# A change to a kernel

A Trainium2 kernel in raw Bass for eight cores. Each change is traced through the code before it is run; then its result is given, and at the end why.

## The inputs

From the reference program:

~~~python
kernel_name = 'mk_hybrid_d1_jaxref_r8_df8f11'
~~~

The reference program's inputs, by name, type and shape, before any split over the cores:

~~~text
L0_attn_a_x: float32 [4, 1024, 128]
L0_attn_a_w_qkv: float32 [128, 384]
L0_attn_a_w_out: float32 [128, 128]
L0_attn_a_b_out: float32 [128]
L0_attn_a_gamma: float32 [128]
L0_attn_a_beta: float32 [128]
L0_attn_b_norm_w: float32 [128]
L0_attn_b_skip_w: float32 [256, 128]
L0_attn_b_in_w: float32 [256, 128]
L0_attn_b_conv_w: float32 [256, 1, 4]
L0_attn_b_conv_b: float32 [256]
L0_attn_b_wd1: float32 [64, 256]
L0_attn_b_wd2: float32 [256, 64]
L0_attn_b_wd2_b: float32 [256]
L0_attn_b_wb: float32 [16, 256]
L0_attn_b_wc: float32 [16, 256]
L0_attn_b_A_log: float32 [256, 16]
L0_attn_b_W_D: float32 [256]
L0_attn_b_out_w: float32 [128, 256]
L0_ffn_w_router: float32 [128, 8]
L0_ffn_fc1_w: float32 [8, 128, 256]
L0_ffn_fc2_w: float32 [8, 128, 128]
L0_ffn_gate_w: float32 [128, 256]
L0_ffn_up_w: float32 [128, 256]
L0_ffn_down_w: float32 [256, 128]
~~~

## The kernel

This version passes the check below. Parts that the changes do not touch are left out, as marked.

~~~python
from contextlib import ExitStack
import concourse.bass as bass
from concourse import mybir
F32 = mybir.dt.float32
F32R = mybir.dt.float32r
BF16 = mybir.dt.bfloat16
ALU = mybir.AluOpType
ACT = mybir.ActivationFunctionType
AX_X = mybir.AxisListType.X
CORES = 8
BATCHES, S, D = 4, 1024, 128
P = 128
TB = S // P
HALF = S // 2
HALVES = S // HALF
CT = HALF // P
H, HD = 16, 8
HG = 4
GROUPS = H // HG
STRIP = P // HG
TERMS = STRIP // HD
E, TOPK, I = 8, 2, 128
NE = E + 2
PARTS = 3
ME, MN, MR, MC = 256, 16, 64, 4
MT = ME // P
UNITS = MN * MT
LOW = MR + 2 * MN
# ... lines 29 to 31 left out
VW = HD + 1
# ... lines 33 to 42 left out
class Tokens:
    def __init__(self, nc, ctx, name):
        sb = lambda n, s: ctx.enter_context(nc.sbuf_tensor(f"{name}_{n}", s, F32))
        sem = lambda n: ctx.enter_context(nc.semaphore(f"{name}_{n}"))
# ... lines 47 to 50 left out
    def take(self, dve, tiles, src):
# ... lines 52 to 58 left out
        dve.tensor_scalar(self.var_eps[:, r], self.moments[:, r, 1], LN_EPS, None, ALU.add).then_inc(self.var_ready, 1)
# ... lines 60 to 68 left out
RING = 3
WARM_START = 8
W_RING = 6
# ... lines 72 to 86 left out
    for (which, half), m in zip(COMPACT, COMPACT_AT):
# ... lines 88 to 95 left out
def attention(nc, k, a, ff):
    with ExitStack() as ctx:
        sb = lambda n, s, d=F32: ctx.enter_context(nc.sbuf_tensor("att_" + n, s, d))
        pb = lambda n, w: ctx.enter_context(nc.psum_tensor("att_" + n, [P, w], F32))
        sem = lambda n: ctx.enter_context(nc.semaphore("att_" + n))
# ... lines 101 to 104 left out
        xn, xnT = k.xn, sb("xnT", [P, S])
# ... lines 106 to 112 left out
        oT = sb("oT", [P, 2, HALF])
        den, inv_den = sb("den", [P, CT, HG]), sb("inv_den", [P, CT, HG])
        scores = [pb(f"scores{j}", 2 * HALF) for j in range(RING)]
        psO, psM = pb("psO", HALF), pb("psM", HALF)
# ... lines 117 to 119 left out
        projected, high_ready, first_split = sem("projected"), sem("high_ready"), sem("first_split")
# ... lines 121 to 124 left out
        o_copied, o_turned, o_steps, o_done = sem("o_copied"), sem("o_turned"), sem("o_steps"), sem("o_done")
        block = ctx.enter_context(nc.Block())
        ff.psX = ff.psY = psM
# ... lines 128 to 140 left out
        def wait_split(eng, which, g, half):
            if (which, g, half) in projects:
                eng.wait_ge(first_split, projects.index((which, g, half)) + 1)
            else:
                eng.wait_ge(strips_loaded[COMPACT.index((which, half))], 16)
        @block.sync
        def _(sp):
            for h in range(HALVES):
                src = a["x"][halves[h]].rearrange("(t p) d -> p t d", p=P)
                sp.dma_start(k.x[:, tiles[h][0]:tiles[h][-1] + 1], src).then_inc(k.x_loaded[h], 16)
            sp.wait_ge(weights_loaded, 4 * 16)
            for dst, name in ((k.b_out, "b_out"), (k.gamma, "gamma"), (k.beta, "beta"), (k.before, "before")):
                sp.dma_start(dst[:, :], a[name].broadcast_to([P, a[name].shape[1]])).then_inc(k.consts_loaded, 16)
            k.load_ffn_weights(sp)
            for n, (which, half) in enumerate(COMPACT):
                cols = halves[half]
                for part, ready in enumerate((compact_high, compact_low)):
                    sp.wait_ge(ready, n + 1)
                    for term in STRIP_TERMS[which][part]:
                        sp.dma_start(strip_rows[which][:, term, :, cols], two_terms[:, n, part].bitcast(F32)).then_inc(strips_stored, 16)
                sp.wait_ge(strips_stored, (n + 1) * TERMS * 16)
                first, last = STRIP_GROUPS[n]
                src = strip_rows[which][first * HG:last * HG, :, :, cols].rearrange("(g j) t c s -> (j t c) g s", j=HG)
                sp.dma_start(qk[which][:, first:last, cols].bitcast(F32), src).then_inc(strips_loaded[n], 16)
            k.load_ssm_weights(sp)
        @block.gpsimd
        def _(pool):
# ... lines 168 to 172 left out
            def split_weight(n):
# ... lines 174 to 176 left out
                pool.tensor_tensor(w_low, wide, w_high.bitcast(F32), ALU.subtract).then_inc(k.w_low_ready, 1)
            def spread_parts():
                pool.wait_ge(k.ident_loaded, 16)
                pool.tensor_copy(k.ident_b[:, :], k.ident[:, :]).then_inc(k.spread_ready, 1)
                pool.wait_ge(k.consts_loaded, k.consts_total)
                pool.tensor_copy(k.spread[:, :, :], k.part_rows[:, :].unsqueeze(2).broadcast_to([P, E, P])).then_inc(k.spread_ready, 1)
# ... lines 183 to 189 left out
            pool.tensor_tensor(k.xn[:, :, :], xn[:, :, :], over(k.b_out), ALU.add).then_inc(k.xn_kept, 1)
            pool.tensor_tensor(k.x[:, :, :], k.x[:, :, :], over(k.beta), ALU.add).then_inc(k.beta_added, 1)
# ... lines 192 to 196 left out
            for t in range(MC):
                pool.tensor_tensor(k.conv_w[:, t], k.in_w[:, :], k.conv_w[:, t], ALU.mult).then_inc(k.made_ready, 1)
            pool.tensor_tensor(k.w_d_diag[:, :, :], k.ident[:, :].unsqueeze(1).broadcast_to([P, MT, P]),
                               k.w_d[:, :].unsqueeze(2).broadcast_to([P, MT, P]), ALU.mult).then_inc(k.w_d_ready, 1)
            pool.wait_ge(k.exp_a, 1)
            pool.tensor_scalar(k.neg_a[:, :, :], k.neg_a[:, :, :], -1.0, 1.0, ALU.mult, ALU.mult).then_inc(k.neg_a_ready, 1)
# ... lines 203 to 206 left out
        def _(act):
            act.dma_start(k.ident[:, :], a["ident"]).then_inc(k.ident_loaded, 16)
            act.dma_start(k.minus_half[:, :], a["minus_half"]).then_inc(k.half_loaded, 16)
            for dst, name in ((low_rows[:, :], "low_rows"), (w_qk["k"][:, :, :], "w_k"), (w_qk["q"][:, :, :], "w_q"), (w_v[:, :], "w_v")):
                act.dma_start(dst, a[name]).then_inc(weights_loaded, 16)
            def v_out(h):
# ... lines 213 to 215 left out
                act.copy(out, v_place[h].rearrange("p (t h d) -> p t h d", t=CT, d=HD)).then_inc(v_ready, 1)
# ... lines 217 to 222 left out
            def o_out(b):
                act.wait_ge(valued, (b + 1) * TB)
                if b >= 2:
                    act.wait_ge(o_turned, b - 1)
                act.copy(oT[:, b % 2], psO[:, :]).then_inc(o_copied, 1)
            for h in range(HALVES):
                act.wait_ge(xn_turned, h + 1)
                act.copy(xnT[:, halves[h]], scores[0][:, halves[h]]).then_inc(xnT_ready, 1)
            def high_out(n, made):
# ... lines 232 to 234 left out
                act.copy(high[:, n % 2], project_place(n)).then_inc(high_ready, 1)
# ... lines 236 to 239 left out
            for m in range(STEPS + 1):
# ... lines 241 to 251 left out
                if kind == "compact":
                    n = COMPACT.index(tuple(what))
                    act.wait_ge(projected, projected_by(m - 1))
                    act.copy(two_terms[:, n, 0], psM[:, :]).then_inc(compact_high, 1)
# ... lines 256 to 261 left out
        def _(dve):
# ... lines 263 to 274 left out
            def split(n):
                which, g, half = projects[n]
                low = 2 + low_of[which]
                dve.wait_ge(high_ready, n + 1)
                dve.scalar_tensor_tensor(out=qk[which][:, g, halves[half]], in0=high[:, n % 2].bitcast(F32),
                                         scalar=low_rows[:, low:low + 1], in1=project_place(n),
                                         op0=ALU.mult, op1=ALU.add).then_inc(first_split, 1)
            for n in range(len(FIRST)):
                split(n)
            def relu(u):
# ... lines 285 to 287 left out
                dve.tensor_scalar(w[:, u % W_RING], scores[u % RING][:, :].rearrange("p (h q) -> p h q", h=2), SCALE, 0.0,
                                  ALU.mult, ALU.max).then_inc(dve_relu, 1)
            step = Chain(o_steps)
            def normalise(b):
                t = psM[:, :].rearrange("p (t h c) -> p t h c", t=CT, h=HG)
                dve.wait_ge(o_turned, b + 1)
# ... lines 294 to 297 left out
                half, g = b // GROUPS, b % GROUPS
                out = k.heads[:, half * CT:(half + 1) * CT, g * HG * HD:(g + 1) * HG * HD].rearrange("p t (h d) -> p t h d", d=HD)
                dve.tensor_tensor(out, t[:, :, :, 0:HD], inv_den[:, :, :].unsqueeze(3).broadcast_to([P, CT, HG, HD]),
                                  ALU.mult).then_inc(o_done, 1)
            for m in range(STEPS + 1):
# ... lines 303 to 310 left out
                if kind == "compact":
                    n = COMPACT.index(tuple(what))
                    dve.wait_ge(compact_high, n + 1)
                    dve.tensor_tensor(two_terms[:, n, 1], psM[:, :], two_terms[:, n, 0].bitcast(F32), ALU.subtract).then_inc(compact_low, 1)
# ... lines 315 to 319 left out
        def _(pe):
            def project(which, g, half, out):
                return pe.matmul(out, w_qk[which][:, g], xnT[:, halves[half]], start=True, stop=True)
            def project_heads(which, half):
                pe.wait_ge(ones_set, 3)
                return pe.matmul(psM[:, :], w_heads[which][:, :], xnT[:, halves[half]], start=True, stop=True)
            def project_v(h):
                for j in range(CT):
                    mm = pe.matmul(v_place[h][:, j * P:(j + 1) * P], xnT[:, (h * CT + j) * P:(h * CT + j + 1) * P], w_v[:, :], start=True, stop=True)
                mm.then_inc(v_projected, 1)
            pe.wait_ge(ones_set, 1)
            ones = v_in[:, 0:CT, 0:P]
            for _ in range(WARM_START):
                pe.matmul(psO[:, :], ones[:, 0], ones, start=True, stop=True)
            pe.wait_ge(k.ident_loaded, 16)
            for h in range(HALVES):
                pe.wait_ge(xn_ready, (h + 1) * CT)
                for t in tiles[h]:
                    mm = pe.transpose(scores[0][:, t * P:(t + 1) * P], xn[:, t], k.ident[:, :])
                mm.then_inc(xn_turned, 1)
            pe.wait_ge(weights_loaded, 4 * 16)
            for n, (which, g, half) in enumerate(FIRST):
                pe.wait_ge(xnT_ready, half + 1)
                project(which, g, half, first_place[n]).then_inc(projected, 1)
            for h in range(HALVES):
                project_v(h)
            def score(m):
                half, g, kt = m // (GROUPS * TB), m // TB % GROUPS, m % TB
                wait_split(pe, "q", g, half)
                wait_split(pe, "k", g, kt // CT)
                for pair in range(2):
# ... lines 351 to 359 left out
                    for j in range(2):
                        r = slice((2 * pair + j) * STRIP, (2 * pair + j + 1) * STRIP)
                        mm = pe.matmul(scores[u % RING][:, j * HALF:(j + 1) * HALF], qk["k"][r, g, kt * P:(kt + 1) * P],
                                       qk["q"][r, g, halves[half]], start=True, stop=True)
                    mm.then_inc(scored, 1)
            def values(m):
                g, kt, b = m // TB % GROUPS, m % TB, m // TB
                if kt == 0:
                    pe.wait_ge(v_ready, HALVES)
                    if b:
                        pe.wait_ge(o_copied, b)
                wait_relu(pe, 2 * m)
                wait_relu(pe, 2 * m + 1)
                for j in range(HG):
                    mm = pe.matmul(psO[j * STRIP:(j + 1) * STRIP, :], v_in[:, kt, (g * HG + j) * VW:(g * HG + j) * VW + STRIP], w[:, (2 * m + j // 2) % W_RING, j % 2],
                                   start=(kt == 0), stop=(kt == TB - 1))
                mm.then_inc(valued, 1)
            def turn(b):
                pe.wait_ge(o_copied, b + 1)
                for t in range(CT):
                    mm = pe.transpose(psM[:, t * P:(t + 1) * P], oT[:, b % 2, t * P:(t + 1) * P], k.ident[:, :])
                mm.then_inc(o_turned, 1)
# ... lines 382 to 410 left out
ORDER = tuple(range(E, NE)) + tuple(range(E))
SHARED = NE - E
WARM, WARM_LOW = 18, 7
RING_H = 3
# ... lines 415 to 417 left out
class Experts:
    def __init__(self, nc, k, ctx, name, first_tile, chunks, after_attention):
        sb = lambda n, s, d=F32: ctx.enter_context(nc.sbuf_tensor(name + "_" + n, s, d))
        sem = lambda n: ctx.enter_context(nc.semaphore(name + "_" + n))
        self.nc, self.k, self.name, self.first_tile, self.chunks, self.after_attention = nc, k, name, first_tile, chunks, after_attention
        self.in_tokens = Tokens(nc, ctx, name + "_in")
        self.xn = sb("xn", [P, CT, D])
        self.xnT = [sb("xnT_" + n, [P, chunks, HALF], F32R) for n in ("high", "low")]
        self.logit, self.rank, self.taken, self.taken_logit = (sb(n, [P, CT, E]) for n in ("logit", "rank", "taken", "taken_logit"))
        self.above, self.equal = sb("above", [P, CT, E, E]), sb("equal", [P, CT, E, E])
        self.logit_sum = sb("logit_sum", [P, CT])
        self.margin, self.half_tanh, self.share, self.rest = (sb(n, [P, CT, E]) for n in ("margin", "half_tanh", "share", "rest"))
        self.parts, self.partsT = sb("parts", [P, CT, P], BF16), sb("partsT", [P, chunks, HALF], BF16)
# ... lines 431 to 439 left out
        if after_attention:
            self.out_tokens = Tokens(nc, ctx, name + "_out")
            self.headsT, self.y, self.yn = sb("headsT", [P, HALF]), sb("y", [P, CT, D]), sb("yn", [P, CT, D])
# ... lines 443 to 450 left out
    def chunk(self, t, c):
        return t[:, self.first_tile + c * CT:self.first_tile + (c + 1) * CT]
# ... lines 453 to 458 left out
    def add_normed(self, pool, c):
        x, yn = self.chunk(self.k.x, c), self.yn
        pool.wait_ge(self.out_tokens.rstd_ready, c + 1)
        pool.wait_ge(self.scaled_ready, (c + 1) * CT)
        for j, t in enumerate(self.tiles(c)):
            pool.tensor_scalar(yn[:, j], yn[:, j], self.out_tokens.rstd[:, t:t + 1], 1.0, ALU.mult, ALU.mult).then_inc(self.yn_ready, 1)
        pool.wait_ge(self.yn_ready, (c + 1) * CT)
        pool.wait_ge(self.k.beta_added, 1)
        pool.tensor_tensor(x, x, yn[:, :, :], ALU.add).then_inc(self.x_added, 1)
    def heads_out(self, act, c):
        act.wait_ge(self.heads_turned, c + 1)
        act.copy(self.headsT[:, :], self.psX[:, :]).then_inc(self.headsT_ready, 1)
    def xn_out(self, act, c):
        act.wait_ge(self.xn_turned, c + 1)
        act.copy(self.xnT[0][:, c], self.psX[:, :]).then_inc(self.xnT_ready, 1)
# ... lines 474 to 476 left out
    def parts_out(self, act, c):
        act.wait_ge(self.parts_turned, c + 1)
        act.copy(self.partsT[:, c], self.psX[:, 0:HALF // 2].bitcast(BF16)).then_inc(self.partsT_ready, 1)
    def out_sum(self, dve, c):
        dve.wait_ge(self.k.xn_kept, 1)
        dve.wait_ge(self.heads_projected, c + 1)
        dve.tensor_tensor(self.y[:, :, :], self.psY[:, :].rearrange("p (t d) -> p t d", d=D), self.chunk(self.k.xn, c), ALU.add).then_inc(self.y_taken, 1)
# ... lines 484 to 486 left out
    def out_scale(self, dve, c):
# ... lines 488 to 490 left out
        for j, t in enumerate(self.tiles(c)):
            dve.scalar_tensor_tensor(out=self.yn[:, j], in0=self.y[:, j], scalar=self.out_tokens.moments[:, t, 0:1], in1=self.k.gamma[:, :],
                                     op0=ALU.subtract, op1=ALU.mult).then_inc(self.scaled_ready, 1)
# ... lines 494 to 503 left out
    def xn_low(self, dve, c):
        dve.wait_ge(self.xnT_ready, c + 1)
        dve.tensor_tensor(self.xnT[1][:, c], self.psX[:, :], self.xnT[0][:, c].bitcast(F32), ALU.subtract).then_inc(self.xn_low_ready, 1)
    def compare(self, dve, c):
        dve.wait_ge(self.routed, c + 1)
        dve.tensor_copy(self.logit[:, :, :], self.psY[:, 0:CT * E].rearrange("p (t e) -> p t e", e=E)).then_inc(self.logit_taken, 1)
        dve.wait_ge(self.logit_taken, c + 1)
        of = self.logit[:, :, :].unsqueeze(3).broadcast_to([P, CT, E, E])
        other = self.logit[:, :, :].unsqueeze(2).broadcast_to([P, CT, E, E])
        self.step.did(dve.tensor_tensor(self.above[:, :, :, :], other, of, ALU.is_gt))
        self.step.did(dve.tensor_tensor(self.equal[:, :, :, :], other, of, ALU.is_equal))
    def rank_experts(self, dve, c):
        above, equal, step = self.above[:, :, :, :], self.equal[:, :, :, :], self.step
        before = self.k.before[:, :].rearrange("p (a b) -> p a b", a=E).unsqueeze(1).broadcast_to([P, CT, E, E])
        dve.wait_ge(self.k.consts_loaded, self.k.consts_total)
        step.wait(dve)
        step.did(dve.tensor_tensor(equal, equal, before, ALU.mult))
        step.wait(dve)
        step.did(dve.tensor_tensor(above, above, equal, ALU.add))
        step.wait(dve)
        step.did(dve.tensor_reduce(self.rank[:, :, :], above, AX_X, ALU.add))
    def take_experts(self, dve, c):
# ... lines 526 to 529 left out
        step.did(dve.tensor_tensor(self.taken_logit[:, :, :], self.logit[:, :, :], self.taken[:, :, :], ALU.mult))
        step.wait(dve)
        step.did(dve.tensor_reduce(self.logit_sum[:, :], self.taken_logit[:, :, :], AX_X, ALU.add))
        step.wait(dve)
        dve.scalar_tensor_tensor(out=self.margin[:, :, :], in0=self.logit_sum[:, :].unsqueeze(2).broadcast_to([P, CT, E]),
                                 scalar=-0.5, in1=self.logit[:, :, :], op0=ALU.mult, op1=ALU.add).then_inc(self.margin_ready, 1)
    def split_shares(self, dve, c):
# ... lines 537 to 539 left out
        step.did(dve.tensor_scalar(share, self.half_tanh[:, :, :], 0.5, 0.5, ALU.mult, ALU.add))
        step.wait(dve)
        step.did(dve.tensor_tensor(share, share, self.taken[:, :, :], ALU.mult))
# ... lines 543 to 545 left out
        step.did(dve.tensor_copy(parts[:, :, 0:E], share))
        step.wait(dve)
        step.did(dve.tensor_tensor(rest, share, parts[:, :, 0:E], ALU.subtract))
        step.wait(dve)
        step.did(dve.tensor_copy(parts[:, :, E:2 * E], rest))
        step.wait(dve)
        dve.tensor_tensor(parts[:, :, 2 * E:3 * E], rest, parts[:, :, E:2 * E], ALU.subtract).then_inc(self.parts_ready, 1)
    def product(self, pe, out, w, x):
        for n, (i, j) in enumerate(((0, 0), (1, 0), (0, 1))):
            mm = pe.matmul(out, w[i], x[j], start=(n == 0), stop=(n == 2))
        return mm
    def turn_heads(self, pe, c):
        if c:
            pe.wait_ge(self.partsT_ready, c)
        for j, t in enumerate(self.tiles(c)):
            mm = pe.transpose(self.psX[:, j * P:(j + 1) * P], self.k.heads[:, t], self.k.ident[:, :])
        mm.then_inc(self.heads_turned, 1)
    def project_heads(self, pe, c):
# ... lines 564 to 567 left out
        for j in range(CT):
            cols = slice(j * P, (j + 1) * P)
            mm = pe.matmul(self.psY[:, cols], self.headsT[:, cols], self.k.w_out[:, :], start=True, stop=True)
        mm.then_inc(self.heads_projected, 1)
    def turn_xn(self, pe, c):
# ... lines 573 to 576 left out
            pe.wait_ge(self.partsT_ready, c)
        for j in range(CT):
            mm = pe.transpose(self.psX[:, j * P:(j + 1) * P], self.xn[:, j], self.k.ident[:, :])
        mm.then_inc(self.xn_turned, 1)
    def route(self, pe, c):
        pe.wait_ge(self.xn_low_ready, c + 1)
        pe.wait_ge(self.k.w_low_ready, len(self.k.ffn_split))
        if self.after_attention:
            pe.wait_ge(self.y_taken, c + 1)
        for j in range(CT):
            mm = self.product(pe, self.psY[:, j * E:(j + 1) * E], [x[:, c, j * P:(j + 1) * P] for x in self.xnT],
                              [w[:, :] for w in self.k.w_router_parts])
        mm.then_inc(self.routed, 1)
    def turn_parts(self, pe, c):
        pe.wait_ge(self.k.spread_ready, 2)
        pe.wait_ge(self.parts_ready, c + 1)
        pe.wait_ge(self.xn_low_ready, c + 1)
        for j in range(CT):
            mm = pe.transpose(self.psX[:, j * P // 2:(j + 1) * P // 2].bitcast(BF16), self.parts[:, j], self.k.ident_b[:, :])
        mm.then_inc(self.parts_turned, 1)
    def run(self, first_done, out=None, beside=None):
        nc, k, chunks, after_attention = self.nc, self.k, self.chunks, self.after_attention
        with ExitStack() as ctx:
            sb = lambda n, s, d=F32: ctx.enter_context(nc.sbuf_tensor(self.name + "_" + n, s, d))
            pb = lambda n: ctx.enter_context(nc.psum_tensor(self.name + "_" + n, [P, HALF], F32))
            sem = lambda n: ctx.enter_context(nc.semaphore(self.name + "_" + n))
            silu, hidden = sb("silu", [P, 2, HALF]), sb("hidden", [P, RING_H, HALF])
            hidden_high, hidden_low = sb("hidden_high", [P, RING_H, HALF], F32R), sb("hidden_low", [P, RING_H, HALF], F32R)
            oT = sb("oT", [P, HALF])
            psP, psG = [pb("psP0"), pb("psP1")], [pb("psG0"), pb("psG1")]
            psC, psO = pb("psC"), pb("psO")
            self.psX, self.psY = pb("psX"), pb("psY")
            p_ready, g_ready, c_ready = sem("p_ready"), sem("g_ready"), sem("c_ready")
            silu_ready, shared_out, hidden_ready = sem("silu_ready"), sem("shared_out"), sem("hidden_ready")
            high_ready, low_ready, down_done = sem("high_ready"), sem("low_ready"), sem("down_done")
            o_copied, o_turned, o_added = sem("o_copied"), sem("o_turned"), sem("o_added")
            self.o_added = o_added
            block = ctx.enter_context(nc.Block())
            w1, w2 = k.w1_parts, k.w2_parts
            def each_expert(eng, stages, body, stages_first=False):
                for c in range(chunks):
                    for s in range(NE):
                        if not stages_first:
                            body(c, s)
                        if c + 1 < chunks:
                            next_stages(eng, stages, c, s)
                        if stages_first:
                            body(c, s)
            def next_stages(eng, stages, c, s):
# ... lines 626 to 648 stand in the diff
                    self.zero_parts(pool)
# ... lines 650 to 659 stand in the diff
            @block.scalar
            def _(act):
                def gate(c, s):
                    n = c * NE + s
# ... lines 664 to 676 stand in the diff
                        gate(*ahead(c, s, 2))
# ... lines 678 to 687 stand in the diff
                    gate(0, 1)
                else:
                    self.xn_out(act, 0)
                    gate(0, 0)
                    self.tanh(act, 0)
                    gate(0, 1)
                    self.parts_out(act, 0)
                each_expert(act, self.act_stages, body)
            @block.vector
# ... lines 697 to 721 stand in the diff
                else:
                    self.in_stats(dve, 0)
                    self.in_norm(dve, 0)
                    self.xn_low(dve, 0)
                    self.compare(dve, 0)
                    self.rank_experts(dve, 0)
                    self.take_experts(dve, 0)
                    hide(0, 0)
                    self.split_shares(dve, 0)
                hide(0, 1)
                each_expert(dve, self.dve_stages, body, True)
            @block.tensor
            def _(pe):
                pe.wait_ge(k.w_low_ready, len(k.ffn_split))
                pe.wait_ge(k.spread_ready, 2)
                def up(c, s):
                    n, e = c * NE + s, ORDER[s]
                    pe.wait_ge(self.xn_low_ready, c + 1)
                    if n >= 2:
                        pe.wait_ge(hidden_ready, n - 1)
                    x = [half[:, c] for half in self.xnT]
                    self.product(pe, psP[s % 2][:, :], [w[:, e, 0:I] for w in w1], x).then_inc(p_ready, 1)
                    self.product(pe, psG[s % 2][:, :], [w[:, e, I:2 * I] for w in w1], x).then_inc(g_ready, 1)
                def share_out(c, s):
                    if s >= SHARED:
                        m = c * E + s - SHARED
                        pe.wait_ge(self.partsT_ready, c + 1)
                        if m:
                            pe.wait_ge(shared_out, m)
# ... lines 751 to 771 stand in the diff
                def body(c, s):
                    if ahead(c, s, 2):
                        share_out(*ahead(c, s, 2))
                    if ahead(c, s, 3):
                        up(*ahead(c, s, 3))
                    down(c, s)
                    if beside and c == chunks - 1:
                        beside.at(pe, "pe", s)
                    if s == NE - 1:
                        turn_out(c)
                if first_done:
                    up(0, 0)
                    self.turn_heads(pe, 1)
                    up(0, 1)
                    self.project_heads(pe, 1)
                else:
                    warm(WARM)
                    self.turn_xn(pe, 0)
                    warm(WARM_LOW)
                    self.route(pe, 0)
                    up(0, 0)
                    up(0, 1)
                up(0, 2)
                if not first_done:
                    self.turn_parts(pe, 0)
                each_expert(pe, self.pe_stages, body)
SSM_RING, ROWS, PARTS_OUT, LAG = 4, 4, 3, 1
WARM_OWN = 4
BANKS, SPREADS = 3, 3
PAD = 4
SOFT_STEPS = MT + 2
UNITS = [(h, n) for h in range(HALVES) for n in range(MN)]
OWN_AT = [UNITS.index((HALVES - 1, n)) for n in range(MN)]
OWN = OWN_AT[0]
FEED_ON_DVE = {0, 1, 3, 7, 11} | {OWN + n for n in range(MN) if n not in (1, 4, 6, 9, 11, 13)}
FEED_ON_POOL = [i not in FEED_ON_DVE for i in range(len(UNITS))]
FEED_PLACE = [sum(FEED_ON_POOL[v] == FEED_ON_POOL[i] for v in range(i)) for i in range(len(UNITS))]
POOL_FEEDS = [i for i in range(len(UNITS)) if FEED_ON_POOL[i]]
EARLY_FEEDS = sum(i < OWN for i in POOL_FEEDS)
FEEDS_AHEAD = {0: (0, 1), 1: (3,), 6: (7,), 9: (11,), 15: (16,)}
OUT_ON_DVE = MN - 2, MN - 1
OUT_ON_POOL = [n not in OUT_ON_DVE for n in range(MN)]
OUT_PLACE_POOL = [n for n in range(MN) if OUT_ON_POOL[n]]
OUT_PLACE = [sum(OUT_ON_POOL[v] == OUT_ON_POOL[n] for v in range(n)) for n in range(MN)]
EARLY_SPREADS = [i for i in range(OWN) if not FEED_ON_POOL[i]]
OWN_SPREADS = [n for n in range(MN) if not FEED_ON_POOL[OWN + n]]
AT_DECAY = dict(normalise=3, xT_out=5, channels_out=15, low_out=16, magnitude=19, soften=21)
SPREAD_AT = ("first", "first", "turn", "convolve") + ("last",) * (len(EARLY_SPREADS) - 4)
CONVOLVE_AT = 1, 6
AT_UNIT = dict(make_delta=14, feed_own=15, store=10)
class StateSpace:
    BESIDE = dict(take=0, root=1, normalise=1, turn=2, xT_out=3, convolve0=3, convolve1=4,
                  channels0=5, channels1=5, lower=5, low_out=6, raise_z=6, magnitude=7, soften=8, make_delta=8, suffix=9)
    def __init__(self, nc, k, ctx, experts):
        sb = lambda n, s, d=F32: ctx.enter_context(nc.sbuf_tensor("ssm_" + n, s, d))
        sem = lambda n: ctx.enter_context(nc.semaphore("ssm_" + n))
# ... lines 828 to 831 left out
        self.xr, self.xT, self.xs = sb("xr", [P, CT, D]), sb("xT", [P, HALVES, PAD + HALF]), sb("xs", [P, MT, S])
# ... lines 833 to 839 left out
        self.low_done, self.low_ready, self.bc_stored = sem("low_done"), sem("low_ready"), sem("bc_stored")
# ... lines 841 to 845 left out
        self.halves = [slice(h * HALF, (h + 1) * HALF) for h in range(HALVES)]
        self.tiles = [list(range(h * CT, (h + 1) * CT)) for h in range(HALVES)]
        self.rows = [slice(h * CT, (h + 1) * CT) for h in range(HALVES)]
    def take(self, dve, h):
# ... lines 850 to 856 left out
        dve.tensor_scalar(self.squares[:, 0, r], var, LN_EPS, None, ALU.add).then_inc(self.squares_ready, 1)
        dve.tensor_scalar(self.squares[:, 1, r], var, 1.0 + LN_EPS, LN_EPS * LN_EPS, ALU.mult, ALU.add).then_inc(self.squares_ready, 1)
        dve.tensor_scalar(self.neg_mean[:, r], self.moments[:, r, 0], -1.0, None, ALU.mult).then_inc(self.squares_ready, 1)
    def root(self, pool, h):
        r = self.rows[h]
        pool.wait_ge(self.squares_ready, 3 * (h + 1))
        half = self.k.minus_half[:, :].rearrange("p (a t) -> p a t", a=2)
        pool.tensor_tensor(self.roots[:, :, r], self.squares[:, :, r], half, ALU.pow).then_inc(self.roots_ready, 1)
# ... lines 865 to 870 left out
    def scaled(self, pool, out, t, root):
        return pool.tensor_scalar(out, self.k.x[:, t], self.neg_mean[:, t:t + 1], self.roots[:, root, t:t + 1], ALU.add, ALU.mult)
# ... lines 873 to 878 left out
    def turn(self, pe, h, psT):
        pe.wait_ge(self.xr_ready, (h + 1) * CT)
        for j in range(CT):
            mm = pe.transpose(psT[:, j * P:(j + 1) * P], self.xr[:, j], self.k.ident[:, :])
        mm.then_inc(self.turned, 1)
# ... lines 884 to 886 left out
    def convolve(self, pe, h, e, psC):
# ... lines 888 to 890 left out
        for t in range(MC):
            first = PAD + 1 - MC + t
            mm = pe.matmul(psC[:, :], self.k.conv_w[:, t, e * P:(e + 1) * P], self.xT[:, h, first:first + HALF], start=(t == 0), stop=(t == MC - 1))
        mm.then_inc(self.conv_done, 1)
    def channels_out(self, act, h, e, psC):
        act.wait_ge(self.conv_done, h * MT + e + 1)
        act.activation(self.xs[:, e, self.halves[h]], psC[:, :], ACT.Silu, bias=self.k.conv_b[:, e:e + 1]).then_inc(self.xs_ready, 1)
    def lower(self, pe, h, psL):
        for e in range(MT):
            pe.wait_ge(self.xs_ready, h * MT + e + 1)
            mm = pe.matmul(psL[0:LOW, :], self.k.w_low[:, e], self.xs[:, e, self.halves[h]], start=(e == 0), stop=(e == MT - 1))
        mm.then_inc(self.low_done, 1)
    def low_out(self, act, h, psL):
        act.wait_ge(self.low_done, h + 1)
        act.copy(self.k.low[0:LOW, self.halves[h]], psL[0:LOW, :]).then_inc(self.low_ready, 1)
    def store_bc(self, sp, h):
        sp.wait_ge(self.low_ready, h + 1)
        sp.dma_start(self.k.bc_rows[:, self.halves[h]], self.k.low[MR:LOW, self.halves[h]]).then_inc(self.bc_stored, 16)
        sp.wait_ge(self.bc_stored, (h + 1) * 16)
    def load_b(self, sp, i):
        h, n = UNITS[i]
        row = FEED_PLACE[i] % ROWS
        sp.dma_start(self.b_all[:, row], self.k.bc_rows[n:n + 1, self.halves[h]].broadcast_to([P, HALF])).then_inc(self.b_loaded[row], 16)
    def raise_z(self, pe, h, psZ):
        pe.wait_ge(self.low_ready, h + 1)
# ... lines 916 to 929 left out
    def make_delta(self, dve, h, psZ):
        dve.wait_ge(self.soft_ready, (h + 1) * SOFT_STEPS)
        for e in range(MT):
            dve.scalar_tensor_tensor(out=self.delta[:, e, self.halves[h]], in0=psZ[e][:, :], scalar=0.0, in1=self.soft[:, e],
                                     op0=ALU.max, op1=ALU.add).then_inc(self.delta_ready, 1)
    def add_up(self, dve):
        first = self.halves[0]
        dve.wait_ge(self.suffix_set, 1 + MT)
        for e in range(MT):
            dve.wait_ge(self.delta_ready, e + 1)
            later = self.delta[:, e, first]
            dve.tensor_tensor_scan(self.suffix[:, e, HALF - 2::-1], self.one[:, 0:1].broadcast_to([P, HALF - 1]), later[:, HALF - 1:0:-1],
                                   0.0, ALU.mult, ALU.add).then_inc(self.suffix_ready, 1)
            dve.scalar_tensor_tensor(out=self.dx[:, e, first], in0=self.delta[:, e, first], scalar=self.k.keep[:, 0:1],
                                     in1=self.xs[:, e, first], op0=ALU.mult, op1=ALU.mult).then_inc(self.dx_ready, 1)
    def feed_on_pool(self, pool, i):
        cols, place = self.halves[UNITS[i][0]], FEED_PLACE[i]
# ... lines 947 to 949 left out
        pool.tensor_tensor(self.feed[:, i % SSM_RING], self.dx[:, :, cols], b, ALU.mult).then_inc(self.pool_feed, 1)
    def feed_own(self, dve):
        cols = self.halves[HALVES - 1]
        for e in range(MT):
            dve.wait_ge(self.delta_ready, (HALVES - 1) * MT + e + 1)
            dve.tensor_tensor(self.dx[:, e, cols], self.delta[:, e, cols], self.xs[:, e, cols], ALU.mult).then_inc(self.dx_ready, 1)
    def at(self, eng, name, s):
        ff = self.experts
        psX, psY = ff.psX, ff.psY
        here = [stage for stage in self.BESIDE if self.BESIDE[stage] == s]
        if name == "dve":
            if "take" in here:
# ... lines 962 to 965 left out
                eng.wait_ge(ff.o_added, 1)
                self.take(eng, 0)
            if "make_delta" in here:
                self.make_delta(eng, 0, (psX, psY))
# ... lines 970 to 976 left out
        if name == "pe":
            if "turn" in here:
                eng.wait_ge(ff.partsT_ready, ff.chunks)
                self.turn(eng, 0, psX)
            if "convolve0" in here:
                eng.wait_ge(ff.o_added, 1)
                eng.wait_ge(ff.logit_taken, ff.chunks)
                self.convolve(eng, 0, 0, psY)
            if "convolve1" in here:
                self.convolve(eng, 0, 1, psX)
            if "lower" in here:
                self.lower(eng, 0, psY)
            if "raise_z" in here:
                self.raise_z(eng, 0, (psX, psY))
        if name == "act":
            if "xT_out" in here:
                self.xT_out(eng, 0, psX)
            if "channels0" in here:
                self.channels_out(eng, 0, 0, psY)
            if "channels1" in here:
                self.channels_out(eng, 0, 1, psX)
            if "low_out" in here:
                self.low_out(eng, 0, psY)
            if "magnitude" in here:
                eng.preload_act_table_set("natural_log_exp_and_others")
                self.magnitude(eng, 0, (psX, psY))
            if "soften" in here:
                self.soften(eng, 0)
        if name == "sp":
# ... lines 1006 to 1008 left out
    def run(self):
        nc, k, xs, xT, halves = self.nc, self.k, self.xs, self.xT, self.halves
        delta, dx, feed, suffix = self.delta, self.dx, self.feed, self.suffix
        with ExitStack() as ctx:
            sb = lambda n, s, d=F32: ctx.enter_context(nc.sbuf_tensor("ssm_" + n, s, d))
            pb = lambda n: ctx.enter_context(nc.psum_tensor("ssm_" + n, [P, HALF], F32))
            sem = lambda n: ctx.enter_context(nc.semaphore("ssm_" + n))
            resid, gate = sb("resid", [P, CT, D]), sb("gate", [P, MT, HALF])
# ... lines 1017 to 1019 left out
            part = sb("part", [P, PARTS_OUT, MT, HALF])
            psD, psX = [pb(f"psD{j}") for j in range(BANKS)], [pb(f"psX{j}") for j in range(2 + SPREADS)]
            psT, psC, psL, psZ = psX[0], psX[1:3], psX[1], psX[2:4]
            psY, psB, psOut = psX[0:2], psX[2:], psD
            early_place = [psX[4], psX[3], psX[4], psX[3]] + [psX[4]] * (len(EARLY_SPREADS) - 4)
# ... lines 1025 to 1035 left out
            channels = [slice(e * P, (e + 1) * P) for e in range(MT)]
# ... lines 1037 to 1046 left out
            def feed_on_dve(dve, i):
# ... lines 1048 to 1054 left out
                dve.tensor_tensor(feed[:, i % SSM_RING], dx[:, :, halves[h]], b, ALU.mult).then_inc(dve_feed, 1)
            def wait_out(eng, n):
                eng.wait_ge(pool_out if OUT_ON_POOL[n] else dve_out, OUT_PLACE[n] + 1)
            def part_place(n):
                return part[:, OUT_PLACE[n] % PARTS_OUT] if OUT_ON_POOL[n] else (self.soft[:, :, :], y)[OUT_PLACE[n]]
            def multiply_out(eng, n):
# ... lines 1061 to 1066 left out
                eng.tensor_tensor(part_place(n), state[:, OWN_AT[n] % SSM_RING], c, ALU.mult).then_inc(pool_out if OUT_ON_POOL[n] else dve_out, 1)
            @block.sync
            def _(sp):
                def next_b(place):
                    sp.wait_ge(pool_feed, place - ROWS + 1)
                    self.load_b(sp, POOL_FEEDS[place])
                def load_c(n):
                    if n >= ROWS:
                        wait_out(sp, n - ROWS)
                    sp.dma_start(c_all[:, n % ROWS], k.bc_rows[MN + n:MN + n + 1, halves[own]].broadcast_to([P, HALF])).then_inc(c_loaded[n % ROWS], 16)
# ... lines 1077 to 1087 left out
            def _(pool):
# ... lines 1089 to 1091 left out
                pool.tensor_tensor(self.shift[:, r], self.neg_mean[:, r], self.roots[:, 1, r], ALU.mult).then_inc(self.roots_ready, 1)
# ... lines 1093 to 1102 left out
                pool.tensor_tensor(own_x, own_x, resid[:, :, :], ALU.add).then_inc(resid_added, 1)
            @block.scalar
            def _(act):
# ... lines 1106 to 1136 left out
                for e in range(MT):
                    act.wait_ge(skip_done, e + 1)
                    act.activation(gate[:, e], psK[e][:, :], ACT.Silu).then_inc(gate_ready, 1)
            @block.vector
            def _(dve):
# ... lines 1142 to 1144 left out
                def shrink(i):
                    n = UNITS[i][1]
                    for e in range(MT):
                        j = i * MT + e
                        dve.wait_ge(decay_ready, j + 1)
                        dve.scalar_tensor_tensor(out=feed[:, i % SSM_RING, e], in0=psD[j % BANKS][:, :], scalar=1.0, in1=feed[:, i % SSM_RING, e],
                                                 op0=ALU.mult, op1=ALU.mult, accum_out=carry[:, n, e:e + 1]).then_inc(walked, 1)
                def scan(i):
                    n = UNITS[i][1]
                    for e in range(MT):
# ... lines 1155 to 1158 left out
                        dve.tensor_tensor_scan(state[:, i % SSM_RING, e], psD[j % BANKS][:, :], feed[:, i % SSM_RING, e],
                                               carry[:, n, e:e + 1], ALU.mult, ALU.add).then_inc(walked, 1)
                self.take(dve, own)
                dve.wait_ge(self.xT_ready, 1)
                dve.tensor_scalar(xT[:, own, 0:PAD], xT[:, 0, HALF:], k.keep[:, 0:1], None, ALU.mult).then_inc(self.halo_ready, 1)
# ... lines 1164 to 1179 left out
                for e in range(MT):
                    dve.wait_ge(gate_ready, e + 1)
                    dve.wait_ge(y_summed, e + 1)
                    dve.tensor_tensor(y[:, e], psY[e][:, :], gate[:, e], ALU.mult).then_inc(y_ready, 1)
                dve.wait_ge(resid_added, 1)
                for e in range(MT):
# ... lines 1186 to 1188 left out
                    dve.tensor_tensor(own_x, own_x, psOut[e][:, :].rearrange("p (t d) -> p t d", d=D), ALU.add).then_inc(out_added, 1)
            @block.tensor
            def _(pe):
# ... lines 1192 to 1212 left out
                pe.wait_ge(self.low_ready, 1)
# ... lines 1214 to 1232 left out
                for n in range(MN):
# ... lines 1234 to 1241 left out
                    for e in range(MT):
                        mm = pe.matmul(psY[e][:, :], k.ident[:, :], part_place(n)[:, e], start=False, stop=(n == MN - 1))
                        if n == MN - 1:
                            mm.then_inc(y_summed, 1)
                    if n != MN - 1:
                        mm.then_inc(summed, 1)
                for e in range(MT):
                    pe.wait_ge(y_ready, e + 1)
                    for j in range(CT):
                        cols = slice(j * P, (j + 1) * P)
                        mm = pe.matmul(psOut[e][:, cols], y[:, e, cols], k.out_w[:, e], start=True, stop=True)
                    mm.then_inc(out_done, 1)
def build_program(nc, a, out):
    with ExitStack() as ctx:
        sb = lambda n, s, d=F32: ctx.enter_context(nc.sbuf_tensor(n, s, d))
        sem = lambda n: ctx.enter_context(nc.semaphore(n))
# ... lines 1258 to 1261 left out
        k.ident, k.ident_b = sb("ident", [P, P]), sb("ident_b", [P, P], BF16)
        k.minus_half = sb("minus_half", [P, TB])
        k.before = sb("before", [P, E * E])
# ... lines 1265 to 1282 left out
        k.xn_kept, k.beta_added, k.zeroed, k.stored = sem("xn_kept"), sem("beta_added"), sem("zeroed"), sem("stored")
        k.made_ready, k.exp_a, k.neg_a_ready, k.w_d_ready = sem("made_ready"), sem("exp_a"), sem("neg_a_ready"), sem("w_d_ready")
        def load_weights(early):
            w_router, w1, w2 = (early.enter_context(nc.sbuf_tensor(n, s, F32)) for n, s in (
# ... lines 1287 to 1292 left out
            def load_ffn_weights(sp):
                sp.dma_start(k.part_rows[:, :], a["part_rows"]).then_inc(k.consts_loaded, 16)
                for dst, src in ((k.w_out[:, :], a["w_out"]), (w_router[:, :], a["w_router"]),
# ... lines 1296 to 1300 left out
                    sp.dma_start(dst, src).then_inc(k.ffn_weights_loaded, 16)
            def load_ssm_weights(sp):
                tiles = lambda name: a[name].rearrange("(t p) c -> p t c", p=P)
                sp.wait_ge(k.zeroed, 2)
                for dst, src in ((k.norm_w[:, :], a["norm_w"]), (k.skip_w[:, :], a["skip_w"]), (k.in_w[:, :], a["in_w"]),
# ... lines 1306 to 1310 left out
                    sp.dma_start(dst, src).then_inc(k.ssm_weights_loaded, 16)
# ... lines 1312 to 1365 left out
~~~

## The check

Each version is built for the chip and then run in the instruction-level simulator with its race detector on. The run must end, and the outputs must be finite and agree with the reference within bounds. A version can fail by a data race, a semaphore race, a deadlock, NaN or inf, wrong values, a read of memory that it has not written, or a refusal by the build. The simulator fills memory that was never written with NaN and refuses most reads of bytes that still belong to an earlier tile.

## Change 1, to the kernel above

~~~diff
--- before.py
+++ after.py
@@ -626,23 +626,41 @@
                 for stage in stages:
                     if NEXT[stage] == s:
                         stages[stage](eng, c + 1)
-            def out_place(c):
-                return psG[0] if beside and c == chunks - 1 else self.psY
+            def out_place(c, more):
+                return ((psG[0], psP[0]) if beside and c == chunks - 1 else (self.psY, self.psX))[more]
+            def down_total(c):
+                return (c + 1) * NE + len(parts_of(c, NE - 1)) - 1
+            def parts_of(c, s):
+                if (c, s) == (chunks - 1, NE - 1):
+                    return [(slice(part * HALF // 2, (part + 1) * HALF // 2), part) for part in range(2)]
+                return [(slice(0, HALF), 0)]
             def ahead(c, s, by):
                 n = c * NE + s + by
                 return divmod(n, NE) if n < chunks * NE else None
             if out is not None:
                 @block.sync
                 def _(sp):
-                    for c in range(chunks):
-                        sp.wait_ge(o_added, c + 1)
-                        dst = out[c * HALF:(c + 1) * HALF].rearrange("(t p) d -> p t d", p=P)
-                        sp.dma_start(dst, self.chunk(k.x, c)).then_inc(k.stored, 16)
-                    sp.wait_ge(k.stored, chunks * 16)
+                    stores = [(c, cols, more) for c in range(chunks) for cols, more in parts_of(c, NE - 1)]
+                    for c, cols, more in stores:
+                        sp.wait_ge(o_added, c + 1 + more)
+                        dst = out[c * HALF + cols.start:c * HALF + cols.stop].rearrange("(t p) d -> p t d", p=P)
+                        sp.dma_start(dst, self.chunk(k.x, c)[:, cols.start // P:cols.stop // P]).then_inc(k.stored, 16)
+                    sp.wait_ge(k.stored, len(stores) * 16)
             if beside is not None:
                 @block.sync
                 def _(sp):
                     beside.at(sp, "sp", 0)
+            LAST_LOW_ON_DVE = out is not None
+            def low_signal(c, s, more):
+                if LAST_LOW_ON_DVE and (c, s) == (chunks - 1, NE - 1):
+                    return hidden_ready, chunks * NE + len(parts_of(c, s)) + more
+                return low_ready, c * NE + s + 1 + more
+            def low_out(eng, c, s):
+                n = c * NE + s
+                for cols, more in parts_of(c, s):
+                    eng.wait_ge(high_ready, n + 1 + more)
+                    eng.tensor_tensor(hidden_low[:, n % RING_H, cols], hidden[:, n % RING_H, cols], hidden_high[:, n % RING_H, cols].bitcast(F32),
+                                      ALU.subtract).then_inc(low_signal(c, s, more)[0], 1)
             @block.gpsimd
             def _(pool):
                 if not first_done:
@@ -650,10 +668,8 @@
                     for stage in self.pool_stages:
                         self.pool_stages[stage](pool, 0)
                 def body(c, s):
-                    n = c * NE + s
-                    pool.wait_ge(high_ready, n + 1)
-                    pool.tensor_tensor(hidden_low[:, n % RING_H], hidden[:, n % RING_H], hidden_high[:, n % RING_H].bitcast(F32),
-                                       ALU.subtract).then_inc(low_ready, 1)
+                    if not LAST_LOW_ON_DVE or (c, s) != (chunks - 1, NE - 1):
+                        low_out(pool, c, s)
                     if beside and c == chunks - 1:
                         beside.at(pool, "pool", s)
                 each_expert(pool, self.pool_stages, body)
@@ -664,13 +680,15 @@
                     act.wait_ge(p_ready, n + 1)
                     if n >= 2:
                         act.wait_ge(hidden_ready, n - 1)
-                    act.activation(silu[:, s % 2], psP[s % 2][:, :], ACT.Silu).then_inc(silu_ready, 1)
+                    for cols, _ in parts_of(c, s):
+                        act.activation(silu[:, s % 2, cols], psP[s % 2][:, cols], ACT.Silu).then_inc(silu_ready, 1)
                 def high_out(c, s):
                     n = c * NE + s
-                    act.wait_ge(hidden_ready, n + 1)
                     if n >= RING_H:
                         act.wait_ge(down_done, n - RING_H + 1)
-                    act.copy(hidden_high[:, n % RING_H], hidden[:, n % RING_H]).then_inc(high_ready, 1)
+                    for cols, more in parts_of(c, s):
+                        act.wait_ge(hidden_ready, n + 1 + more)
+                        act.copy(hidden_high[:, n % RING_H, cols], hidden[:, n % RING_H, cols]).then_inc(high_ready, 1)
                 def body(c, s):
                     high_out(c, s)
                     if ahead(c, s, 2):
@@ -678,10 +696,11 @@
                     if beside and c == chunks - 1:
                         beside.at(act, "act", s)
                     if s == NE - 1:
-                        act.wait_ge(down_done, (c + 1) * NE)
                         if c:
                             act.wait_ge(o_turned, c)
-                        act.copy(oT[:, :], psO[:, :]).then_inc(o_copied, 1)
+                        act.wait_ge(down_done, down_total(c))
+                        for cols, _ in parts_of(c, s):
+                            act.copy(oT[:, cols], psO[:, cols]).then_inc(o_copied, 1)
                 if first_done:
                     gate(0, 0)
                     self.heads_out(act, 1)
@@ -697,25 +716,29 @@
             def _(dve):
                 def hide(c, s):
                     n = c * NE + s
-                    dve.wait_ge(silu_ready, n + 1)
-                    if s >= SHARED:
-                        m = c * E + s - SHARED
-                        dve.wait_ge(c_ready, m + 1)
-                        dve.tensor_tensor(silu[:, s % 2], silu[:, s % 2], psC[:, :], ALU.mult).then_inc(shared_out, 1)
-                        dve.wait_ge(shared_out, m + 1)
-                    dve.wait_ge(g_ready, n + 1)
-                    if n >= RING_H:
-                        dve.wait_ge(low_ready, n - RING_H + 1)
-                    dve.tensor_tensor(hidden[:, n % RING_H], silu[:, s % 2], psG[s % 2][:, :], ALU.mult).then_inc(hidden_ready, 1)
+                    for cols, more in parts_of(c, s):
+                        dve.wait_ge(silu_ready, n + 1 + more)
+                        if s >= SHARED:
+                            m = c * E + s - SHARED
+                            dve.wait_ge(c_ready, m + 1)
+                            dve.tensor_tensor(silu[:, s % 2, cols], silu[:, s % 2, cols], psC[:, cols], ALU.mult).then_inc(shared_out, 1)
+                            dve.wait_ge(shared_out, m + 1 + more)
+                        dve.wait_ge(g_ready, n + 1)
+                        if n >= RING_H:
+                            dve.wait_ge(low_ready, n - RING_H + 1)
+                        dve.tensor_tensor(hidden[:, n % RING_H, cols], silu[:, s % 2, cols], psG[s % 2][:, cols], ALU.mult).then_inc(hidden_ready, 1)
                 def body(c, s):
                     if ahead(c, s, 2):
                         hide(*ahead(c, s, 2))
                     if beside and c == chunks - 1:
                         beside.at(dve, "dve", s)
                     if s == NE - 1:
-                        dve.wait_ge(o_turned, c + 1)
-                        dve.tensor_tensor(self.chunk(k.x, c), self.chunk(k.x, c), out_place(c)[:, :].rearrange("p (t d) -> p t d", d=D),
-                                          ALU.add).then_inc(o_added, 1)
+                        if LAST_LOW_ON_DVE and c == chunks - 1:
+                            low_out(dve, c, s)
+                        for cols, more in parts_of(c, s):
+                            x = self.chunk(k.x, c)[:, cols.start // P:cols.stop // P]
+                            dve.wait_ge(o_turned, c + 1 + more)
+                            dve.tensor_tensor(x, x, out_place(c, more)[:, cols].rearrange("p (t d) -> p t d", d=D), ALU.add).then_inc(o_added, 1)
                 dve.wait_ge(k.consts_loaded, k.consts_total)
                 if first_done:
                     hide(0, 0)
@@ -751,21 +774,23 @@
                         pe.matmul(psC[:, :], k.spread[:, ORDER[s]], self.partsT[:, c], start=True, stop=True).then_inc(c_ready, 1)
                 def down(c, s):
                     n, e = c * NE + s, ORDER[s]
-                    pe.wait_ge(high_ready, n + 1)
                     if s == 0 and c:
                         pe.wait_ge(o_copied, c)
-                    pe.matmul(psO[:, :], w2[0][:, e], hidden_high[:, n % RING_H], start=(s == 0), stop=False)
-                    pe.matmul(psO[:, :], w2[1][:, e], hidden_high[:, n % RING_H], start=False, stop=False)
-                    pe.wait_ge(low_ready, n + 1)
-                    pe.matmul(psO[:, :], w2[0][:, e], hidden_low[:, n % RING_H], start=False, stop=(s == NE - 1)).then_inc(down_done, 1)
+                    for cols, more in parts_of(c, s):
+                        pe.wait_ge(high_ready, n + 1 + more)
+                        pe.matmul(psO[:, cols], w2[0][:, e], hidden_high[:, n % RING_H, cols], start=(s == 0), stop=False)
+                        pe.matmul(psO[:, cols], w2[1][:, e], hidden_high[:, n % RING_H, cols], start=False, stop=False)
+                        pe.wait_ge(*low_signal(c, s, more))
+                        pe.matmul(psO[:, cols], w2[0][:, e], hidden_low[:, n % RING_H, cols], start=False, stop=(s == NE - 1 and cols.stop == HALF)).then_inc(down_done, 1)
                 def turn_out(c):
-                    pe.wait_ge(o_copied, c + 1)
                     pe.wait_ge(self.logit_taken, min(c + 2, chunks))
                     if c:
                         pe.wait_ge(o_added, c)
-                    for j in range(CT):
-                        mm = pe.transpose(out_place(c)[:, j * P:(j + 1) * P], oT[:, j * P:(j + 1) * P], k.ident[:, :])
-                    mm.then_inc(o_turned, 1)
+                    for cols, more in parts_of(c, NE - 1):
+                        pe.wait_ge(o_copied, c + 1 + more)
+                        for j in range(cols.start // P, cols.stop // P):
+                            mm = pe.transpose(out_place(c, more)[:, j * P:(j + 1) * P], oT[:, j * P:(j + 1) * P], k.ident[:, :])
+                        mm.then_inc(o_turned, 1)
                 def warm(products):
                     for _ in range(products):
                         pe.matmul(psC[:, :], k.ident_b[:, :], k.spread[:, 0:HALF // P], start=True, stop=True)
~~~

### Trace

1. The hunks in order.
 - `out_place(c, more)` returns psY/psX, or psG[0]/psP[0] beside the state space. `down_total`, `parts_of` and split stores on `k.stored` are new.
 - `low_signal` and `low_out` are new; the last low subtraction moves from Pool to DVE when `out` is given, and signals on `hidden_ready`.
 - Pool `body` skips that last trip.
 - ACT `gate` and `high_out` split by columns (silu, hidden_high).
 - ACT's psO copy is split and waits for `down_total(c)`.
 - DVE `hide` is split; the final add is split and preceded by `low_out`.
 - PE `down` and `turn_out` are split, and the `stop` flag changes.

2. Shapes. With NE = 10, call N = chunks*NE. Only (chunks-1, 9), n = N-1, gives two parts: columns 0:256 with more=0 and 256:512 with more=1. Every other trip gives slice(0,512), more=0, which is the old range. `cols.start // P:cols.stop // P` gives 0:2 and 2:4, so `rearrange("p (t d) -> p t d", d=D)` of 256 columns gives t=2 on both sides. DRAM rows c*512+0:256 give t=2 as well. Shapes agree.

3. `silu_ready`. Trips 0..N-2 bring N-1, and the last gate brings N and N+1. `dve.wait_ge(silu_ready, n + 1 + more)` asks for N and N+1. The p_ready wait covers both parts. The slot guard `hidden_ready, n - 1` is N-2, reached once hide(N-3) ends, so the older silu slot is free. ACT writing columns 256:512 while DVE multiplies 0:256 in place touches disjoint bytes.

4. `shared_out`. For the last m = chunks*E-1, part 0 raises it to m+1 and waits m+1; part 1 raises it to m+2 and waits m+2. PE's `share_out` waits `shared_out, m`, satisfied by the previous expert. No later share_out can be let through early by the extra count. Closed.

5. `hidden_ready`. The last hide gives N and N+1. ACT's `hidden_ready, n + 1 + more` asks N and N+1. DVE then does `low_out` in body(chunks-1, 9), after the hide issued two bodies earlier, giving N+2 and N+3. `low_signal` asks chunks*NE + 2 + more, so N+2 and N+3. Could another increment satisfy PE's N+2? All increments come from DVE, whose queue the Trainium skill (PSUM — Partial Sum Buffer) calls strict FIFO, and each `low_out` part is itself behind ACT's high copies, which are behind the hidden writes. Counts match, with no second producer.

6. `low_ready` without Pool's last trip. Its waiters are hide, at n-2 (at most N-3+1 = N-2), and PE down for n ≤ N-2, at most N-1. Pool still gives N-1. In the beside run, where `out` is None as `LAST_LOW_ON_DVE` then stays false, Pool raises it to N and N+1, matching PE's `n + 1 + more`.

7. Does DVE's last low write overwrite hidden_low slot n%3 while PE still reads trip N-4? DVE waits high_ready N; ACT gave that only after `down_done, n - RING_H + 1` = N-3, meaning trips up to N-4 completed. Closed. DVE reads hidden written by DVE itself: the chain hidden_ready → ACT copy → high_ready → DVE wait orders it, so no bare same-engine read remains. Both SBUF inputs start at partition 0, and an F32R output by DVE is already used in `xn_low`.

8. Deadlock in the tail? DVE body 9 waits high_ready N; ACT body 9 needs hidden_ready N, from DVE's body 7, and down_done N-3. PE needs high_ready N, then hidden_ready N+2, then high_ready N+1, then N+3. DVE's first part does not wait for PE. ACT's psO copies wait down_done N+1: N-1 single trips plus two gives N+1. With chunks=2, for c=0 `down_total` is 10+1-1 = 10 as before. Everything advances.

9. PSUM accumulation. Trips s=0..8 write psO[:, :] with start at s=0. The last trip adds halves with start=False, so no bit is cleared; by the Trainium skill's PSUM page such a write adds where the bit is set, and every column's bit is set. `stop` is true only on columns 256:512. Does leaving 0:256 without a stop spoil it? The same page says `last_mm` has no observable effect and that a synchronised read of a partial sum is allowed. The bank's final matmul carries the stop, and ACT reads neither half before down_done N+1. Whether the simulator tracks groups more finely is not shown; the values are settled.

10. Bank conflicts. ACT copies psO halves only after all PE writes to psO. PE's first transposes meanwhile write another bank. DVE adds part 0 from psY while PE writes part 1 to psX, or psG[0] against psP[0]: different banks. Two parts in one bank would collide, and `[more]` separates them.

11. Who last used psX, newly written in turn_out? In the out run, the last chunk's psX held xn (read by ACT and by DVE's xn_low) and then the parts. `turn_parts` waited xn_low_ready, and PE's `share_out` waited `partsT_ready, c + 1`, so ACT's read ended. psY keeps the logit_taken wait. For the beside run, psP[0] was last read by gate(N-2). silu_ready → hide(N-2) → hidden_ready → ACT high_out → high_ready, which PE waited for in down. psG[0] is covered by the same hide. Trip N-1 uses index 1.

12. oT. ACT waits `o_turned, c` before overwriting: chunk 0's transposes are done. o_copied rises to c+1 and c+2; PE waits c+1+more. PE's `o_copied, c` at s=0 involves only chunk 0's single increment. The moved o_copied wait still precedes each transpose.

13. o_turned and o_added for chunks=2: 1, then 2 and 3. DVE waits 1, 2, 3; in the out run, with one chunk, SP waits 1 and 2. There `stores` has two entries and `k.stored` is waited at 32, all increments of these DMAs. Storing tiles 0:2 of the chunk while DVE adds tiles 2:4 is disjoint. `ff.o_added` waits for 1 in the state space are met by chunk 0 as before. Other users of `k.stored`, if any, stand in left-out lines.

14. Forecast. The riskiest new points are the unstopped left half of psO and the write into psX; the latter is closed by `pe.wait_ge(self.partsT_ready, c + 1)`, the former by down_done N+1 and the bank's closing stop. All counters line up at the final trip, so the version is expected to pass; the residual doubt is the simulator's view of `stop` and any unseen uses of `k.stored`.

Verdict before the run: it passes the check (chance of passing: 86 in 100).

### Result

The version passed the check. It also gave the right result on a Trainium2 chip.

## Why change 1 passed

A near version failed with a data race:

~~~text
PsumBankConflict: PSUM bank conflict (core 0): Activation READ(ffn1_psP1) and the earlier PE WRITE(ffn1_psP1) both use PSUM bank 1, partitions 0-31, and nothing orders them: the earlier instruction is PE instruction #837 and engine Activation is only synchronized with PE instructions through #831.
Prior Instruction I-2712 :  PE Matmult out=[dt.float32@ffn1_psP1_set+256:[[512, 128], [1, 256]]] in=[dt.float32r@ffn1_xnT_low_set+768:[[1024, 128], [1, 256]], dt.float32r@w1_high_set+1792:[[2560, 128], [1, 128]]] start_tensor_calc=False stop_tensor_calc=True tile_size=(128, 128) tile_position=(0, 0)  update:S[ffn1_p_ready]++1
[cut]
~~~

From that version to this one (the hunks that bear on the fault; 2 others are left out):

~~~diff
--- before.py
+++ after.py
@@ -627,6 +627,8 @@
                     if NEXT[stage] == s:
                         stages[stage](eng, c + 1)
-            def out_place(c):
-                return psG[0] if beside and c == chunks - 1 else self.psY
+            def out_place(c, more):
+                return ((psG[0], psP[0]) if beside and c == chunks - 1 else (self.psY, self.psX))[more]
+            def down_total(c):
+                return (c + 1) * NE + len(parts_of(c, NE - 1)) - 1
             def parts_of(c, s):
                 if (c, s) == (chunks - 1, NE - 1):
@@ -672,8 +678,8 @@
                 def gate(c, s):
                     n = c * NE + s
+                    act.wait_ge(p_ready, n + 1)
                     if n >= 2:
                         act.wait_ge(hidden_ready, n - 1)
-                    for cols, more in parts_of(c, s):
-                        act.wait_ge(p_ready, n + 1 + more)
+                    for cols, _ in parts_of(c, s):
                         act.activation(silu[:, s % 2, cols], psP[s % 2][:, cols], ACT.Silu).then_inc(silu_ready, 1)
                 def high_out(c, s):
@@ -693,6 +699,6 @@
                         if c:
                             act.wait_ge(o_turned, c)
-                        for cols, more in parts_of(c, s):
-                            act.wait_ge(down_done, (c + 1) * NE + more)
+                        act.wait_ge(down_done, down_total(c))
+                        for cols, _ in parts_of(c, s):
                             act.copy(oT[:, cols], psO[:, cols]).then_inc(o_copied, 1)
                 if first_done:
@@ -718,5 +724,5 @@
                             dve.tensor_tensor(silu[:, s % 2, cols], silu[:, s % 2, cols], psC[:, cols], ALU.mult).then_inc(shared_out, 1)
                             dve.wait_ge(shared_out, m + 1 + more)
-                        dve.wait_ge(g_ready, n + 1 + more)
+                        dve.wait_ge(g_ready, n + 1)
                         if n >= RING_H:
                             dve.wait_ge(low_ready, n - RING_H + 1)
@@ -733,5 +739,5 @@
                             x = self.chunk(k.x, c)[:, cols.start // P:cols.stop // P]
                             dve.wait_ge(o_turned, c + 1 + more)
-                            dve.tensor_tensor(x, x, out_place(c)[:, cols].rearrange("p (t d) -> p t d", d=D), ALU.add).then_inc(o_added, 1)
+                            dve.tensor_tensor(x, x, out_place(c, more)[:, cols].rearrange("p (t d) -> p t d", d=D), ALU.add).then_inc(o_added, 1)
                 dve.wait_ge(k.consts_loaded, k.consts_total)
                 if first_done:
@@ -757,8 +763,7 @@
                     if n >= 2:
                         pe.wait_ge(hidden_ready, n - 1)
-                    for cols, _ in parts_of(c, s):
-                        x = [half[:, c, cols] for half in self.xnT]
-                        self.product(pe, psP[s % 2][:, cols], [w[:, e, 0:I] for w in w1], x).then_inc(p_ready, 1)
-                        self.product(pe, psG[s % 2][:, cols], [w[:, e, I:2 * I] for w in w1], x).then_inc(g_ready, 1)
+                    x = [half[:, c] for half in self.xnT]
+                    self.product(pe, psP[s % 2][:, :], [w[:, e, 0:I] for w in w1], x).then_inc(p_ready, 1)
+                    self.product(pe, psG[s % 2][:, :], [w[:, e, I:2 * I] for w in w1], x).then_inc(g_ready, 1)
                 def share_out(c, s):
                     if s >= SHARED:
@@ -776,6 +781,6 @@
                         pe.matmul(psO[:, cols], w2[0][:, e], hidden_high[:, n % RING_H, cols], start=(s == 0), stop=False)
                         pe.matmul(psO[:, cols], w2[1][:, e], hidden_high[:, n % RING_H, cols], start=False, stop=False)
-                        pe.wait_ge(low_ready, n + 1 + more)
-                        pe.matmul(psO[:, cols], w2[0][:, e], hidden_low[:, n % RING_H, cols], start=False, stop=(s == NE - 1)).then_inc(down_done, 1)
+                        pe.wait_ge(*low_signal(c, s, more))
+                        pe.matmul(psO[:, cols], w2[0][:, e], hidden_low[:, n % RING_H, cols], start=False, stop=(s == NE - 1 and cols.stop == HALF)).then_inc(down_done, 1)
                 def turn_out(c):
                     pe.wait_ge(self.logit_taken, min(c + 2, chunks))
@@ -785,5 +790,5 @@
                         pe.wait_ge(o_copied, c + 1 + more)
                         for j in range(cols.start // P, cols.stop // P):
-                            mm = pe.transpose(out_place(c)[:, j * P:(j + 1) * P], oT[:, j * P:(j + 1) * P], k.ident[:, :])
+                            mm = pe.transpose(out_place(c, more)[:, j * P:(j + 1) * P], oT[:, j * P:(j + 1) * P], k.ident[:, :])
                         mm.then_inc(o_turned, 1)
                 def warm(products):
~~~

The place most likely to break is a bank shared by two column halves of one trip. Splitting the last trip lets one engine start on columns 0:256 while PE still writes 256:512, and PSUM conflicts go by bank, not by column: the Trainium skill's PSUM page has disjoint columns of one bank and quadrant colliding too, and the message names bank 1, partitions 0-31.

The near version split `up`, and ACT waited `p_ready, n + 1 + more`, so its first Silu read of psP1 began with PE's second product for psP1 unordered. The printed PE write covers 256 columns from offset 256, while ACT was synchronized only through #831.

Here `up` again writes the whole bank in one product with one `p_ready` increment, and `gate` waits `act.wait_ge(p_ready, n + 1)` before either half. The same cut recurred in three more places, each closed now: `g_ready, n + 1` before DVE reads psG; `act.wait_ge(down_done, down_total(c))`, which holds both psO copies until the last matmul; and `out_place(c, more)`, which puts the two transposed halves in psY/psX or psG[0]/psP[0], so PE fills one bank while DVE reads the other. Only the psP1 pair is in the message; that the other three would conflict was not run separately.

The trace in hindsight. The forecast was right. Step 10 decided it, with step 8's count for `down_total` (N-1 single trips plus two, N+1); step 3 noted that one p_ready wait covers both parts, without naming the bank hazard there. Step 6 has a false count: it gives hide's wait as "n-2 (at most N-3+1 = N-2)", but hide waits n - RING_H + 1 = n-2, and n is at most N-1, so the most is N-3. Pool still supplies N-1, so nothing follows. The pass settles for the simulator the unstopped left half of psO. `k.stored` (step 13) rested on left-out lines; the pass shows no fault there.

To carry over. When a trip over one PSUM bank is split by columns so that engines overlap, check for each bank that the reader waits for the bank's last write, or that each part has its own bank.
